# A change to a kernel

A Trainium2 kernel in raw Bass for eight cores. Each change is traced through the code before it is run; then its result is given, and at the end why.

## The inputs

From the reference program:

~~~python
kernel_name = 'mk_recurrent_d1_jaxref_1024_638c44'
def setup_inputs(seed: int = 0):
    np.random.seed(seed)
    _w = jnp.asarray
    def _L0_attn_setup():
        import jax, jax.numpy as jnp
        import numpy as np
        D_MODEL = 1024
        N_HEADS = 16
        def get_freqs(seq, n_dim):
            inv = 1.0 / 10000.0 ** (jnp.arange(0, n_dim, 2, dtype=jnp.float32) / n_dim)
            pos = jnp.arange(seq, dtype=jnp.float32)
            return pos[:, None] * inv[None, :]
        def rope(x, freq):
            xf = x.astype(jnp.float32)
            x1 = xf[..., 0::2]
            x2 = xf[..., 1::2]
            cos = jnp.cos(freq)[None, :, None, :]
            sin = jnp.sin(freq)[None, :, None, :]
            r1 = x1 * cos - x2 * sin
            r2 = x1 * sin + x2 * cos
            out = jnp.stack([r1, r2], axis=-1).reshape(x.shape)
            return out.astype(x.dtype)
        key = jax.random.key(seed)
        k1, k2, k3, k4, k5 = jax.random.split(key, 5)
        batch, seq = (2, 2048)
        x = jax.random.normal(k1, (batch, seq, D_MODEL), dtype=jnp.float16)
        scale = jnp.float16(0.02)
        qw = jax.random.normal(k2, (D_MODEL, D_MODEL), dtype=jnp.float16) * scale
        kw = jax.random.normal(k3, (D_MODEL, D_MODEL), dtype=jnp.float16) * scale
        vw = jax.random.normal(k4, (D_MODEL, D_MODEL), dtype=jnp.float16) * scale
        ow = jax.random.normal(k5, (D_MODEL, D_MODEL), dtype=jnp.float16) * scale
        return {'x': x, 'qw': qw, 'kw': kw, 'vw': vw, 'ow': ow}
    _L0_attn_in = _L0_attn_setup()
    def _L0_ffn_setup():
        import jax, jax.numpy as jnp
        import numpy as np
        K = 2
        key = jax.random.key(seed)
        k1, k2, k3, k4 = jax.random.split(key, 4)
        B, S, D, E, O = (4, 2048, 1024, 8, 1024)
        x = jax.random.normal(k1, (B, S, D), dtype=jnp.float32)
        Wg = jax.random.normal(k2, (E, D), dtype=jnp.float32) * 0.02
        We = jax.random.normal(k3, (E, O, D), dtype=jnp.float32) * (1.0 / np.sqrt(D))
        be = jax.random.normal(k4, (E, O), dtype=jnp.float32) * 0.01
        return {'x': x, 'Wg': Wg, 'We': We, 'be': be}
    _L0_ffn_in = _L0_ffn_setup()
    _d = {
        "L0_attn_x": _L0_attn_in["x"],
        "L0_attn_qw": _L0_attn_in["qw"],
        "L0_attn_kw": _L0_attn_in["kw"],
        "L0_attn_vw": _L0_attn_in["vw"],
        "L0_attn_ow": _L0_attn_in["ow"],
        "L0_ffn_Wg": _L0_ffn_in["Wg"],
        "L0_ffn_We": _L0_ffn_in["We"],
        "L0_ffn_be": _L0_ffn_in["be"],
    }
    _x0 = _d["L0_attn_x"]
    _d["L0_attn_x"] = jax.random.normal(jax.random.fold_in(jax.random.key(seed), 1), (16, 2048, 1024), dtype=_x0.dtype)
    del _x0
    return _d
~~~

## The kernel

This version passes the check below. Parts that the changes do not touch are left out, as marked.

~~~python
import contextlib
import numpy as np
import concourse.bass as bass
import concourse.mybir as mybir
from concourse.bass_utils import run_bass_kernel_spmd
F32 = mybir.dt.float32
F16 = mybir.dt.float16
I32 = mybir.dt.int32
ALU = mybir.AluOpType
AF = mybir.ActivationFunctionType
AX = mybir.AxisListType
NCORE = 8
D = 1024
S = 2048
NSEQ = 2
T = NSEQ * S
NT = T // 128
NTS = S // 128
NH = 16
HD = 64
NCH = 8
NE = 8
NQG = 4
NG = T // 512
NSLOT = T * 2 // 128 + NE - 1
NROW = NSLOT * 128
EPS16 = float(np.float16(1e-5))
NHP = NH // 2
VP = 192
XG = 4
NGRP = (NSLOT + XG - 1) // XG
SC = 1.0 / 32.0
# ... lines 33 to 63 stand in the diff
for _lo in (0, 4):
    QK += [(g, pr) for g in range(GA, NG) for pr in range(_lo, _lo + 4)]
USE = [8 * i for i in range(GA)] + [8 * GA + 4 * i for i in range(6)]
# ... lines 67 to 71 left out
def _turn(slot, pos, t, gated=True):
    TURNS.setdefault((slot, pos), []).append((t, gated))
    if gated:
# ... lines 75 to 102 left out
for _i, _g in enumerate((1,) + STAT_ORDER):
    for _t in range(4 * _g, 4 * _g + 4):
        RC[_t] = 5 + _i
TURN_SEQ = [(t, True) for t in range(4)]
# ... lines 107 to 114 left out
GATE_SEQ = [t for g in GATE_ORDER for t in range(4 * g, 4 * g + 4)]
# ... lines 116 to 131 left out
N = len(STEPS)
NI = N // 2
# ... lines 134 to 136 left out
def make_plan():
# ... lines 138 to 144 left out
    def qk_atoms(gps):
        return [("qk", (gp, ab, c)) for gp in gps for ab in range(2)
                for c in range(NCH)]
    for i, g in enumerate(range(GA, NG)):
        front += v_atoms(g)
        front += qk_atoms(range(8 * GA + 4 * i, 8 * GA + 4 * i + 4))
    front += qk_atoms(range(8 * GA + 12, 64))
    front.append(("fdone", 0))
# ... lines 153 to 171 stand in the diff
        lastu[4 * (hu // NHP) + qg] = u
    def load(n):
        w = 512 - first_col(STEPS[n][3], STEPS[n][4])
# ... lines 175 to 178 left out
    for i in range(NI):
# ... lines 180 to 182 left out
        act.append(a0 + a1 + (1.7 if tail else 0.0))
        pe.append(p0 + p1)
    quota = [0.0] * NI
    def spread(lo_i, hi_i, n):
        lo, hi = 0.0, 20.0
        for _ in range(60):
            lam = (lo + hi) / 2
            got = sum(max(0.0, (lam * act[i] - pe[i]) / 0.216)
                      for i in range(lo_i, hi_i))
            lo, hi = (lam, hi) if got < n else (lo, lam)
        for i in range(lo_i, hi_i):
# ... lines 194 to 200 stand in the diff
    g_last = False
    credit = 0.0
    seen = set()
    a_next = 0
# ... lines 205 to 211 stand in the diff
    gated = []
    zs_at = {}
# ... lines 214 to 238 stand in the diff
        plan.append((kind, j))
        if kind in ("half0", "begin"):
# ... lines 241 to 271 stand in the diff
    def act_ops(i, most):
        done = 0
        for x in list(gated):
            k, stage, at = x
            if stage == 3:
                if at < i:
                    plan.append(("zs", k))
                    zs_at[k] = i
                    gated.remove(x)
                    try_gather(i)
            elif at < i or stage > 0:
# ... lines 283 to 289 stand in the diff
        if due_x is not None:
            plan.append(("tailx", due_x))
            due_x = None
        act_ops(i, 4 if len(gated) > 3 else 2)
        if i < NI:
            credit += quota[i]
        while credit >= 1.0 and (units or open_) and i < NI:
# ... lines 297 to 327 left out
    try_aload(NI)
    k = NI + 1
    while units or open_:
# ... lines 331 to 334 left out
            try_aload(k)
            continue
        put(k, open_.pop(0))
# ... lines 338 to 349 stand in the diff
for _kind, _j in PLAN:
    _u = unit_of(_kind, _j)
    if _u is not None and _u not in UID:
# ... lines 353 to 360 stand in the diff
        MOE_N[_j[:2]] = len(MOE_N)
def bank(*u):
    return UID[u] % 2, UID[u] // 2
def build_nc():
    nc = bass.Bass("TRN2", target_bir_lowering=False)
    x_h = nc.dram_tensor("x_c", [T, D], F16, kind="ExternalInput").ap()
    qw_h = nc.dram_tensor("qw", [D, D], F16, kind="ExternalInput").ap()
    kw_h = nc.dram_tensor("kw", [D, D], F16, kind="ExternalInput").ap()
    vw_h = nc.dram_tensor("vw", [D, D], F16, kind="ExternalInput").ap()
    ow_h = nc.dram_tensor("ow", [D, D], F16, kind="ExternalInput").ap()
    wg_h = nc.dram_tensor("wg", [NE, D], F32, kind="ExternalInput").ap()
# ... lines 372 to 380 left out
    out_h = nc.dram_tensor("out_c", [T, D], F32, kind="ExternalOutput").ap()
    we16 = nc.dram_tensor("we16", [16, 128, NE * 512], F16,
                          kind="Internal").ap()
    q_sp = nc.dram_tensor("q_sp", [NSEQ, 4, 2, 128, S], F16,
                          kind="Internal").ap()
    k_sp = nc.dram_tensor("k_sp", [NSEQ, 4, 2, 128, S], F16,
                          kind="Internal").ap()
    v_sp = nc.dram_tensor("v_sp", [NSEQ, NHP, 128, NTS, VP], F16,
                          kind="Internal").ap()
# ... lines 390 to 396 stand in the diff
            nc.sbuf_tensor(name, shape, dt))[:]
        AR = sbt("AR", [128, 102400], F16)
        ar0 = nc.sbuf_base - 204800
        def c16(off, cols):
            return AR[:, off // 2:off // 2 + cols]
        def c32(off, cols):
            return AR[:, off // 2:off // 2 + 2 * cols].bitcast(F32)
# ... lines 404 to 431 left out
        kT = [c16(65536, 2048), c16(79872, 2048)]
        qT = [c16(69632, 2048), c16(83968, 2048)]
        vS = [c16(73728, NTS * VP), c16(88064, NTS * VP)]
        expb = [c16(94208 + 2048 * i, 1024) for i in range(4)]
        att = [c16(102400 + 1024 * i, 512) for i in range(2)]
        wmTs = c16(104448, 256)
        at2 = [c32(196608 + 2048 * i, 512) for i in range(2)]
        lnb = c32(200704, 512)
        rb = c32(202752, 512)
        xsT = [c16(188416, 4096), c16(180224, 4096)]
# ... lines 442 to 460 stand in the diff
        cap = sbt("cap", [128, 128], F16)
        wgT = sbt("wgT", [128, NCH * 24], F16)
# ... lines 463 to 470 stand in the diff
        r8 = [sbt("r8_%d" % i, [128, 8], F32) for i in range(8)]
        rts = sbt("rts", [1, NSLOT + 1], F32)
        warm = sbt("warm", [128, 4], F32)
        bst = sbt("bst", [128, 48], F32)
        mv = sbt("mv", [128, 2 * NT], F32)
        mvh = sbt("mvh", [128, 2 * NT], F16)
        mneg = sbt("mneg", [128, NT], F32)
        s16 = sbt("s16", [128, NT], F16)
        r16 = sbt("r16", [128, NT], F16)
        rcp = sbt("rcp", [128, NT], F32)
# ... lines 481 to 489 left out
        w132 = sbt("w132", [128, NT], F32)
        w232 = sbt("w232", [128, NT], F32)
# ... lines 492 to 494 left out
        PC6 = ctx.enter_context(nc.psum_tensor("PC6", [128, 512], F32))[:]
        PC7 = ctx.enter_context(nc.psum_tensor("PC7", [128, 512], F32))[:]
        PCs = [PC6, PC7]
        t6 = PC6.bitcast(F16)
        t7 = PC7.bitcast(F16)
        one = lambda n: ctx.enter_context(nc.semaphore(n))
        ring = lambda n, k: [one("%s%d" % (n, i)) for i in range(k)]
# ... lines 502 to 506 left out
        s_zer, s_one, s_cap, s_von = (one("s_zer"), one("s_one"),
                                      one("s_cap"), one("s_von"))
        s_wgs, s_wgp, s_wgt = one("s_wgs"), one("s_wgp"), one("s_wgt")
        s_bn, s_xc, s_rc, s_xn = (one("s_bn"), one("s_xc"), one("s_rc"),
                                  one("s_xn"))
        s_s16, s_sqr = one("s_s16"), one("s_sqr")
        s_tp, s_tev = one("s_tp"), one("s_tev")
        s_gate, s_gev, s_v, s_vev = (one("s_gate"), one("s_gev"),
                                     one("s_v"), one("s_vev"))
        s_qk, s_rope, s_add = one("s_qk"), one("s_rope"), one("s_add")
        s_rv, s_msk, s_cnt, s_route = (one("s_rv"), one("s_msk"),
# ... lines 518 to 530 stand in the diff
                                          one("s_pve"))
        s_ln, s_rb, s_att = one("s_ln"), one("s_rb"), one("s_att")
        s_cmb, s_sig, s_zs, s_ot = (one("s_cmb"), ring("s_sig", 3),
                                    one("s_zs"), one("s_ot"))
        s_mm, s_ev = ring("s_mm", 2), ring("s_ev", 2)
        d3 = lambda a: a.rearrange("q (t e) -> q t e", e=8)
        bc = lambda a: a.unsqueeze(2).broadcast_to([128, NT, 8])
        pair = lambda a, lo, hi: a.rearrange("q (hh c) -> q hh c",
                                             hh=2)[:, :, lo:hi]
        rows = lambda t: slice(t * 128, (t + 1) * 128)
# ... lines 541 to 553 left out
            b = 2 if g == 6 else (0 if g == 7 else g % 2)
            return xnT[b][:, c * 512:(c + 1) * 512]
        def ev(e, *u):
# ... lines 557 to 565 stand in the diff
            for t in range(1, 4):
                e.dma_start(xtile(t), x_h[rows(t), :]).then_inc(sx0[t], 16)
# ... lines 568 to 605 left out
            for kind, j in PLAN:
# ... lines 607 to 623 left out
                elif kind == "wm" and j[0] == 1:
                    for hf in range(2):
# ... lines 626 to 630 left out
                        ).then_inc(swm, 16)
# ... lines 632 to 650 left out
                elif kind == "moe" and j[2] == NCH - 1:
                    t, half = j[0], j[1]
                    n = MOE_N[(t, half)]
                    if t % XG == XG - 1 or t == NSLOT - 1:
                        x = half * NGRP + t // XG + 2
                        b, k = bank("moe", t, half)
                        e.wait_ge(s_mm[b], k + 1)
# ... lines 658 to 664 stand in the diff
                        e.dma_start(wcol[x][:, :], we16[x, :, :]
                                    ).then_inc(swe, 16)
# ... lines 667 to 696 stand in the diff
        def load_x(e, g):
            e.dma_start(
                xn[:, 4 * g * D:4 * (g + 1) * D].rearrange(
# ... lines 700 to 740 left out
        def load_xs(e, x):
            g = x % NGRP
            n = min(XG * 128, NROW - g * XG * 128)
# ... lines 744 to 747 left out
        def load_a(e, a):
            b, gi = a % 2, A_GROUP[a]
            s, tg = gi // 4, gi % 4
            last = max(u for u, un in enumerate(UNITS)
                       if un[1] // NHP == s and un[2] == tg)
# ... lines 753 to 761 stand in the diff
                        ).then_inc(saT[b], 16)
        def gpsimd_prog(e):
# ... lines 764 to 766 left out
            e.dma_start(be16s[0:8, :], be_h[:, :]).then_inc(sbe, 16)
# ... lines 768 to 785 left out
            bound = e.to_reg(NROW - 1)
            e.wait_ge(s_pos, 1)
            e.wait_ge(szf, 16)
            for t in range(NT):
                for pi in (pos1i, pos2i):
                    e.indirect_dma_start(
# ... lines 792 to 795 left out
                        bounds_check=bound, oob_is_err=False
                    ).then_inc(ssc[t // 4], 16)
            e.wait_ge(s_zix, 1)
            for x in range(NE):
                e.indirect_dma_start(
# ... lines 801 to 804 left out
                    bounds_check=bound, oob_is_err=False
# ... lines 806 to 818 left out
            ev(e, "tr", 31, 0)
            cast_in(4)
            ev(e, "v", 31, 0)
            ev(e, "v", 31, 1)
# ... lines 823 to 826 left out
            ev(e, "qk", 51, 0)
            ev(e, "qk", 51, 1)
# ... lines 829 to 842 stand in the diff
                    ev(e, "moe", NSLOT - 1, 1)
                    for i in range(4):
                        e.wait_ge(sys_[i], 16 * len(range(i, 2 * NSLOT, 4)))
# ... lines 846 to 874 stand in the diff
        def vector_prog(e):
            e.memset(ones16[:, :], 1.0).then_inc(s_one)
# ... lines 877 to 885 left out
            def centre(lo, hi):
# ... lines 887 to 896 left out
                e.tensor_scalar(s16[:, lo:hi], mk[:, 1, :], EPS16, None,
                                op0=ALU.add).then_inc(s_s16)
                e.wait_ge(s_bn, nb[0])
                for t in range(lo, hi):
                    e.tensor_scalar(xtile(t), xtile(t), mneg[:, t:t + 1],
                                    None, op0=ALU.add).then_inc(s_xc)
# ... lines 903 to 914 left out
            def gate_sum(q):
                g = GATE_ORDER[q]
                e.wait_ge(s_gate, 4 * (q + 1))
                e.tensor_reduce(
# ... lines 919 to 921 left out
                    axis=AX.X, op=ALU.add).then_inc(s_gev)
            def turned_by(gp, ab, PG):
                src = PG.unsqueeze(1).broadcast_to([128, 2, 512])
# ... lines 925 to 941 left out
            def rope(gp):
                PG = PA if gp % 2 == 0 else PB
# ... lines 944 to 957 left out
            e.tensor_copy(wgs[0:8, 0:D], wgf[0:8, :]).then_inc(s_wgs)
# ... lines 959 to 962 left out
            e.tensor_copy(wgs[0:8, D:2 * D], wgr[0:8, :]).then_inc(s_wgs)
# ... lines 964 to 975 left out
            def done(ins):
# ... lines 977 to 980 left out
            def top(lg, oh, vmax, sel):
# ... lines 982 to 1008 left out
            def place():
# ... lines 1010 to 1039 left out
                for oh, pi, pf in ((oh1, pos1i, w1t), (oh2, pos2i, w2t)):
# ... lines 1041 to 1048 left out
                    else:
                        e.tensor_copy(pi[:, :], pf[:, :]).then_inc(s_pos)
# ... lines 1051 to 1072 left out
                done(e.tensor_reduce(
                    rts[0:1, 0:NSLOT],
                    rte[0:1, :].rearrange("q (i e) -> q i e", e=8),
                    axis=AX.X, op=ALU.add))
                e.wait_ge(s_rv, nv[0])
                done(e.tensor_scalar(rts[0:1, 0:NSLOT], rts[0:1, 0:NSLOT],
                                     float(NE - 1), 512.0, op0=ALU.min,
                                     op1=ALU.mult))
                e.wait_ge(s_rv, nv[0])
# ... lines 1082 to 1091 stand in the diff
                                ).then_inc(s_w)
                e.wait_ge(s_w, 1)
                e.reciprocal(w1t[:, :], dent[:, :]).then_inc(s_w)
# ... lines 1095 to 1099 left out
                e.tensor_copy(w132[:, :], w116[:, :]).then_inc(s_w)
                e.wait_ge(s_w, 6)
                e.tensor_copy(w232[:, :], w216[:, :]).then_inc(s_w)
                e.tensor_tensor(d3(wm32[:, :]), d3(oh1), bc(w132[:, :]),
                                op=ALU.mult).then_inc(s_w)
                e.wait_ge(s_w, 8)
                e.tensor_tensor(d3(l2a[:, :]), d3(oh2), bc(w232[:, :]),
                                op=ALU.mult).then_inc(s_w)
# ... lines 1108 to 1129 left out
            e.tensor_scalar(cap[:, :], tri[:, :], 65504.0, None,
                            op0=ALU.mult).then_inc(s_cap)
# ... lines 1132 to 1134 left out
            for kind, j in PLAN:
                if kind == "tr":
# ... lines 1137 to 1139 left out
                    e.tensor_copy(xnT_of(t), (t6, t7)[b].rearrange(
                        "p (c n) -> p c n", c=NCH)).then_inc(s_ev[b])
                elif kind == "v" and j[2] == NCH - 1:
# ... lines 1143 to 1150 left out
                    ).then_inc(s_ev[b])
                elif kind == "qk" and j[2] == NCH - 1:
# ... lines 1153 to 1157 left out
                    turned_by(gp, ab, PCs[b]).then_inc(s_ev[b])
# ... lines 1159 to 1162 left out
                elif kind == "wm":
# ... lines 1164 to 1166 left out
                    e.tensor_copy(wmTs[:, 128 * hf:128 * hf + 128],
                                  (t6, t7)[b][:, 0:128]).then_inc(s_ev[b])
# ... lines 1169 to 1192 left out
                elif kind == "moe" and j[2] == NCH - 1:
                    t, half = j[0], j[1]
                    b, k = bank("moe", t, half)
# ... lines 1196 to 1198 left out
                    if n >= 4:
                        e.wait_ge(sys_[n % 4], 16 * (n // 4))
                    e.wait_ge(s_mm[b], k + 1)
# ... lines 1202 to 1248 stand in the diff
                                  for t in range(4 * g, 4 * g + 4)])}
            def root(lo, hi):
                e.wait_ge(s_s16, RC[lo])
# ... lines 1252 to 1259 left out
            def turned():
                t, gated = TURN_SEQ[ti[0]]
                ti[0] += 1
                e.wait_ge(s_tp, ti[0])
                src = t6.rearrange("p (c n) -> p c n", c=NCH)
                if t < 16 or not gated:
                    e.copy(xnT_of(t), src).then_inc(s_tev)
# ... lines 1267 to 1269 left out
            def v_out(i):
                g, tt, half = i // 8, (i // 2) % 4, i % 2
# ... lines 1272 to 1320 left out
            for kind, j in PLAN:
# ... lines 1322 to 1348 left out
                elif kind == "act":
                    k, stage = j
                    y1, y2 = y1b[y1_slot(k)], y2b[y2_slot(k)]
                    if stage == 0:
                        e.wait_ge(s_cmb, CMB_N[k])
                        e.activation(y2[:, :], y1[:, :], AF.Exp,
                                     scale=-1.0).then_inc(s_sig[0])
                    elif stage == 1:
                        e.wait_ge(s_sig[0], CMB_N[k])
                        e.activation(y2[:, :], y2[:, :], AF.Ln,
                                     bias=1.0).then_inc(s_sig[1])
                    else:
                        e.wait_ge(s_sig[1], CMB_N[k])
                        e.activation(y2[:, :], y2[:, :], AF.Exp,
                                     scale=-1.0).then_inc(s_sig[2])
        def tensor_prog(e):
            ti = [0]
            turn_no = {}
            def turn():
                t, gated = TURN_SEQ[ti[0]]
# ... lines 1369 to 1378 left out
            def gate(t):
                q, tt = GATE_SEQ.index(t) // 4, t % 4
# ... lines 1381 to 1430 left out
            for slot in range(GA):
                for p in range(16):
                    if p < 8 and slot > 0:
                        v_half(4 * slot + p // 2, p % 2)
                    elif p >= 8:
# ... lines 1436 to 1441 left out
                        PG = PA if gp % 2 == 0 else PB
# ... lines 1443 to 1472 left out
            def unit(kind, a, half):
                b, k = bank(kind, a, half)
                if k > 0:
                    e.wait_ge(s_ev[b], k)
                elif b == 0:
                    e.wait_ge(s_tev, len(TURN_SEQ))
                else:
                    e.wait_ge(s_zix, 1)
                return b
            reg = rv = None
            for kind, j in PLAN:
# ... lines 1484 to 1564 left out
                elif kind == "moe":
                    t, half, c = j
                    if c == 0:
# ... lines 1568 to 1571 left out
                        elif t == 0:
                            e.wait_ge(swe, 128)
# ... lines 1574 to 1582 left out
                    tt = t % XG
                    mi = e.matmul(
                        PCs[b][:, :],
                        xb[:, c * 512 + tt * 128:c * 512 + (tt + 1) * 128],
# ... lines 1587 to 1590 left out
                    if c == NCH - 1:
                        mi.then_inc(s_mm[b])
# ... lines 1593 to 1622 stand in the diff
                                  c * 512 + (tt + 1) * 128],
                        owS[:, c * D + half * 512:
                            c * D + (half + 1) * 512],
# ... lines 1626 to 1685 left out
    return out.reshape(16, S, D).astype(np.float32, copy=False)
~~~

## The check

Each version is built for the chip and then run in the instruction-level simulator with its race detector on. The run must end, and the outputs must be finite and agree with the reference within bounds. A version can fail by a data race, a semaphore race, a deadlock, NaN or inf, wrong values, a read of memory that it has not written, or a refusal by the build. The simulator fills memory that was never written with NaN and refuses most reads of bytes that still belong to an earlier tile. The race detector takes semaphore waits and drains, with what follows from them, as order. Queue order serves between TensorE's matmuls and transposes, except in the row-tile case below; on another engine it does not order a compute instruction's write after an earlier compute instruction's read, whatever the distance. It also counts as data races, when nothing orders them, two engines on one PSUM bank and 32-partition quadrant, reads included; two matmuls from different row tiles of one tiling mode into one bank and quadrant; and two Pool instructions in which different Q7 cores both read or both write the same 16 partitions, the cores being counted from each operand's start partition. A wait on an engine's compute instruction covers its earlier compute instructions. Most reads of SBUF or PSUM bytes last written under another tensor's name are refused, padding included.

## Change 1, to the kernel above

~~~diff
--- before.py
+++ after.py
@@ -33,31 +33,43 @@
 GA = 5
 POOL_ADDS = 28
 FRONT_TO = 100
-OUT_FROM = 284
-OA_IN = 9
+OUT_FROM = 278
+OA_IN = 12
 LAND = 5
-LAST_ITEMS = 4
-ITEMS = ([(t, (0,)) for t in range(NTS)] + [(t, (1,)) for t in range(NTS)]
-         + [(t, (0, 1)) for t in range(NTS, NT)])
+LAST_ITEMS = 8
+ITEMS = [(t, 0) for t in range(NTS)]
+A_GROUP = [0, 1, 2, 3]
+A_LAST = [3, 7, 11, 15]
+for _g in range(NQG):
+    ITEMS += [(t, 1) for t in range(4 * _g, 4 * _g + 4)]
+    A_LAST.append(len(ITEMS) - 1)
+    ITEMS += [(t + NTS, half) for t in range(4 * _g, 4 * _g + 4)
+              for half in range(2)]
+    A_LAST.append(len(ITEMS) - 1)
+    A_GROUP += [_g, _g + NQG]
 NIT = len(ITEMS)
-NHALF = 2 * NTS
-NY1H, NY2H, NYF = 13, 7, 6
-A_GROUP = (0, 1, 2, 3, 0, 1, 2, 3, 4, 5, 6, 7)
+A_OF = [next(a for a in range(12) if k <= A_LAST[a]) for k in range(NIT)]
+STASH = [k for k in range(NIT) if ITEMS[k][0] >= NTS and ITEMS[k][1] == 0]
+ZQ = [[k for x in zip(range(NTS), STASH) for k in x],
+      [k for k in range(NTS, NIT) if k not in STASH]]
 W_LATE = [2 * c + 1 for c in range(NCH)]
+def z_order(k):
+    return (0, ZQ[0].index(k)) if k in ZQ[0] else (1, ZQ[1].index(k))
 def y1_slot(k):
-    if k < NTS:
-        return k % 7
-    return (k - NTS + 7) % NY1H if k < NHALF else NY1H + (k - NHALF) % NYF
+    ph, n = z_order(k)
+    return 5 + n % 18 if ph else n % 5
 def y2_slot(k):
-    if k < NTS:
-        return k % 3
-    return (k - NTS + 3) % NY2H if k < NHALF else NY2H + (k - NHALF) % NYF
+    ph, n = z_order(k)
+    return 4 + n % 12 if ph else n % 4
+def fa_slot(k):
+    return STASH.index(k) % 6
 def ot_slot(k):
-    return k % 2 if k < NHALF else 2 + (k - NHALF) % 3
+    return k % 2 if k < NTS else 2 + (k - NTS) % 5
 def xt_slot(k):
-    return k % 4 if k < NHALF else 4 + k % 2
-def before(slot, k):
-    return [i for i in range(k) if slot(i) == slot(k)]
+    return k % 2 if k < NTS else 2 + (k - NTS) % 6
+Z_ALL = ZQ[0] + ZQ[1]
+def before(slot, k, seq=tuple(range(NIT))):
+    return [i for i in seq[:seq.index(k)] if slot(i) == slot(k)]
 def after(slot, k):
     return next((i for i in range(k + 1, NIT) if slot(i) == slot(k)), None)
 QK = [(g, pr) for g in range(GA) for pr in range(8)]
@@ -153,19 +165,18 @@
     def m_unit(j, half):
         return [("moe", (j, half, c)) for c in range(NCH)]
     def o_unit(k):
-        return [("o", (k, half, c)) for half in ITEMS[k][1]
-                for c in range(NCH)]
+        return [("o", (k, c)) for c in range(NCH)]
     moe = [m_unit(j, 0) for j in range(NSLOT)] + [[("half0", 0)]]
+    due = {15 + (56 * k) // OA_IN: k for k in range(OA_IN)}
     for j in range(NSLOT):
         moe.append(m_unit(j, 1))
-        if j >= 18 and (j - 18) % 6 == 0 and (j - 18) // 6 < OA_IN:
-            moe.append(o_unit((j - 18) // 6))
+        if j in due:
+            moe.append(o_unit(due[j]))
     moe.append([("begin", 0)])
     outs = [o_unit(k) for k in range(OA_IN, NIT)]
-    g_units = [[("g", (k, half)) for k in r for half in ITEMS[k][1]]
-               for r in (range(NHALF), range(NHALF, NIT))]
-    n_moe = sum(len(b) for b in moe) + 2 * OA_IN
-    n_outs = sum(len(b) for b in outs) + 2 * NT - 2 * OA_IN
+    g_units = [[("g", k) for k in q] for q in ZQ]
+    n_moe = sum(len(b) for b in moe) + 32
+    n_outs = sum(len(b) for b in outs) + 32
     blocks = [[x] for x in front] + moe + outs
     lastu = {}
     for u, (v, hu, qg, n0, n1) in enumerate(UNITS):
@@ -194,7 +205,7 @@
             quota[i] = max(0.0, (lo * act[i] - pe[i]) / 0.216)
     spread(0, FRONT_TO, len(front))
     spread(FRONT_TO, OUT_FROM, n_moe)
-    spread(OUT_FROM, NI, n_outs - 16 * LAST_ITEMS)
+    spread(OUT_FROM, NI, n_outs - 8 * LAST_ITEMS)
     plan = []
     units = list(blocks)
     open_ = []
@@ -205,7 +216,9 @@
     o_done = -1
     a_at = {}
     y_at = {}
-    y_next = [0, NTS, NHALF]
+    y_todo = [list(q) for q in ZQ]
+    s_todo = list(STASH)
+    s_at = {}
     tb_done = -1
     due_x = None
     due_b = []
@@ -214,25 +227,33 @@
     def try_aload(i):
         nonlocal a_next
         while ("half0" in seen and a_next < len(A_GROUP)
-               and (a_next < 2 or o_done >= 4 * (a_next - 2) + 3)
+               and (a_next < 2 or o_done >= A_LAST[a_next - 2])
                and tb_done >= lastu[A_GROUP[a_next]]):
             plan.append(("aload", a_next))
             a_at[a_next] = i
             a_next += 1
     def try_gather(i):
-        for x, (mark, end) in enumerate((("half0", NTS), ("begin", NHALF),
-                                         ("begin", NIT))):
-            while mark in seen and y_next[x] < end:
-                k = y_next[x]
-                if x == 1 and y_next[0] < NTS:
+        for x, mark in enumerate(("half0", "begin")):
+            while mark in seen and y_todo[x]:
+                k = y_todo[x][0]
+                u1 = before(y1_slot, k, Z_ALL)[-1:]
+                u2 = before(y2_slot, k, Z_ALL)[-1:]
+                if any(u not in zs_at for u in u1 + u2):
                     break
-                if any(u > o_done for u in before(y1_slot, k)[-1:]):
+                if any(u > o_done for u in u1 if u not in STASH):
                     break
-                if any(u not in zs_at for u in before(y2_slot, k)[-1:]):
+                if any(zs_at[u] >= i - 1 for u in u1 if u in STASH):
                     break
                 plan.append(("gather", k))
                 y_at[k] = i
-                y_next[x] += 1
+                y_todo[x].pop(0)
+        while "begin" in seen and s_todo:
+            k = s_todo[0]
+            if any(u > o_done for u in before(fa_slot, k, STASH)[-1:]):
+                break
+            plan.append(("sload", k))
+            s_at[k] = i
+            s_todo.pop(0)
     def put(i, atom):
         nonlocal o_done
         kind, j = atom
@@ -241,31 +262,33 @@
             seen.add(kind)
             try_aload(i)
             try_gather(i)
-        if kind == "g" and j[1] == ITEMS[j[0]][1][-1]:
-            gated.append([j[0], 0, i])
-        if kind == "o" and j[1:] == (ITEMS[j[0]][1][-1], NCH - 1):
+        if kind == "g":
+            gated.append([j, 0, i])
+        if kind == "o" and j[1] == NCH - 1:
             o_done = j[0]
             try_gather(i)
     def ready(unit, i):
         if unit[0][0] != "o":
             return True
         k = unit[0][1][0]
-        a = k // 4
+        a = A_OF[k]
+        if k in STASH:
+            return (a in a_at and a_at[a] <= i - 4
+                    and s_at.get(k, i) <= i - 4)
         return (a in a_at and a_at[a] <= i - 4
                 and zs_at.get(k, i) < i)
     def choose(i):
         nonlocal g_last
         if not g_last and len(gated) < 6:
             for q in g_units:
-                if q and y_at.get(q[0][1][0], i) <= i - LAND:
+                if q and y_at.get(q[0][1], i) <= i - LAND:
                     g_last = True
                     return [q.pop(0)]
         g_last = False
-        for x in range(min(3, len(units))):
+        for x in range(min(16, len(units))):
             if ready(units[x], i):
-                if x and units[x][0][0] == "o":
-                    break
-                if any(b[0][0] == "o" for b in units[:x])                         and units[x][0][0] == "begin":
+                if any(b[0][0] == "o" for b in units[:x]) \
+                        and units[x][0][0] in ("begin", "o"):
                     break
                 return units.pop(x)
         return None
@@ -283,7 +306,7 @@
                 while x[1] < 3 and done < most:
                     plan.append(("act", (k, x[1])))
                     x[1], x[2] = x[1] + 1, i
-                    done += len(ITEMS[k][1])
+                    done += 1
     for i in range(NI + 1):
         if i < NI:
             plan.append(("S", i))
@@ -338,12 +361,14 @@
         try_aload(k)
     return plan
 def unit_of(kind, j):
-    if kind in ("v", "qk", "moe", "o"):
+    if kind in ("v", "qk", "moe"):
         return (kind, j[0], j[1])
+    if kind == "o":
+        return (kind, j[0], 0)
     if kind in ("tr", "wm"):
         return (kind, j[0], 0)
     if kind == "g":
-        return (kind, j[0], j[1])
+        return (kind, j, 0)
     return None
 PLAN = make_plan()
 UID = {}
@@ -353,8 +378,8 @@
         UID[_u] = len(UID)
 MOE_N, CMB_N, ZS_N = {}, {}, {}
 for _kind, _j in PLAN:
-    if _kind == "g" and _j[1] == ITEMS[_j[0]][1][-1]:
-        CMB_N[_j[0]] = len(CMB_N) + 1
+    if _kind == "g":
+        CMB_N[_j] = len(CMB_N) + 1
     if _kind == "zs":
         ZS_N[_j] = len(ZS_N) + 1
     if _kind == "moe" and _j[2] == 0:
@@ -390,7 +415,10 @@
     at_sp = nc.dram_tensor("at_sp", [NSEQ, D, S], F16, kind="Internal").ap()
     wmT_sp = nc.dram_tensor("wmT_sp", [NE, T], F16, kind="Internal").ap()
     xs_sp = nc.dram_tensor("xs_sp", [NROW, D], F16, kind="Internal").ap()
-    y_sp = nc.dram_tensor("y_sp", [NROW, D], F32, kind="Internal").ap()
+    y_sp = nc.dram_tensor("y_sp", [2 * NROW, 512], F32,
+                          kind="Internal").ap()
+    zs_sp = nc.dram_tensor("zs_sp", [NTS * 128, 512], F32,
+                           kind="Internal").ap()
     ctx = contextlib.ExitStack()
     with ctx:
         sbt = lambda name, shape, dt: ctx.enter_context(
@@ -442,19 +470,17 @@
         ysb = [c32(172032 + 2048 * i, 512) for i in range(4)]
         owS = c16(0, 8192)
         aT = [c16(32768 + 8192 * i, 4096) for i in range(2)]
-        y1b = ([c32(106496 + 2048 * i, 512) for i in range(7)]
-               + [c32(16384 + 2048 * i, 512) for i in range(6)]
-               + [c32(147456 + 8192 * i, 1024) for i in range(6)])
-        y2b = ([c32(120832, 512)]
-               + [c32(126976 + 2048 * i, 512) for i in range(2)]
-               + [c32(28672 + 2048 * i, 512) for i in range(2)]
-               + [c32(131072 + 2048 * i, 512) for i in range(2)]
-               + [c32(151552 + 8192 * i, 1024) for i in range(6)])
-        ot = ([c32(139264 + 2048 * i, 512) for i in range(2)]
-              + [c32(49152 + 4096 * i, 1024) for i in range(3)])
-        xt = ([c16(143360 + 1024 * i, 512) for i in range(4)]
-              + [c16(61440 + 2048 * i, 1024) for i in range(2)])
-        wmT2 = [c16(122880, S)[0:8, :], c16(135168, S)[0:8, :]]
+        y1b = ([c32(106496 + 2048 * i, 512) for i in range(5)]
+               + [c32(147456 + 2048 * i, 512) for i in range(18)])
+        y2b = ([c32(116736 + 2048 * i, 512) for i in range(4)]
+               + [c32(16384 + 2048 * i, 512) for i in range(8)]
+               + [c32(131072 + 2048 * i, 512) for i in range(4)])
+        fab = [c32(184320 + 2048 * i, 512) for i in range(6)]
+        ot = ([c32(124928 + 2048 * i, 512) for i in range(2)]
+              + [c32(49152 + 2048 * i, 512) for i in range(5)])
+        xt = ([c16(129024 + 1024 * i, 512) for i in range(2)]
+              + [c16(59392 + 1024 * i, 512) for i in range(6)])
+        wmT2 = c16(139264, T)[0:8, :]
         tri = sbt("tri", [128, 128], F16)
         idn = sbt("idn", [128, 128], F16)
         ones16 = sbt("ones16", [128, 128], F16)
@@ -463,8 +489,7 @@
         be16s = sbt("be16s", [8, D], F16)
         pos1i = sbt("pos1i", [128, NT], I32)
         pos2i = sbt("pos2i", [128, NT], I32)
-        hix = [[sbt("hix%d%d" % (x, h), [128, NT], I32) for h in range(2)]
-               for x in range(2)]
+        hix = [sbt("hix%d" % x, [128, NT], I32) for x in range(2)]
         eidx = sbt("eidx", [1, NSLOT + 1], I32)
         tili = sbt("tili", [128, 8], I32)
         zidx = sbt("zidx", [128, 8], I32)
@@ -518,13 +543,13 @@
                                        one("s_cnt"), one("s_route"))
         s_pos, s_zix = one("s_pos"), one("s_zix")
         s_edt, s_w, s_wm = one("s_edt"), one("s_w"), one("s_wm")
-        swm, swm2, sow, swe = (one("swm"), ring("swm2_", 2), one("sow"),
-                               one("swe"))
+        swm, swm2, sow, swe = one("swm"), one("swm2"), one("sow"), one("swe")
         ssc, swe2 = ring("ssc", 8), one("swe2")
         skv, sat = ring("skv", 2), ring("sat", 2)
         sxs, sys_, sy = (ring("sxs", 2), ring("sys", 4),
-                         ring("sy", NY2H + NYF))
-        saT, sxt, so = ring("saT", 2), ring("sxt", 6), ring("so", 5)
+                         ring("sy", 16))
+        saT, sxt, so = ring("saT", 2), ring("sxt", 8), ring("so", 7)
+        ssp, sfa = ring("ssp", 5), ring("sfa", 6)
         s_hix = one("s_hix")
         s_sc, s_ex, s_cau, s_pv, s_pve = (one("s_sc"), one("s_ex"),
                                           one("s_cau"), one("s_pv"),
@@ -557,9 +582,8 @@
             b, k = bank(*u)
             e.wait_ge(s_ev[b], k + 1)
         def item(k):
-            t, halves = ITEMS[k]
-            c0 = 512 * halves[0]
-            return t, halves, slice(c0, c0 + 512 * len(halves))
+            t, half = ITEMS[k]
+            return t, half, slice(512 * half, 512 * half + 512)
         def sync_prog(e):
             e.dma_start(xtile(0), x_h[rows(0), :]).then_inc(sx0[0], 16)
             e.dma_start(idn[:, :], idn_h[:, :]).then_inc(sidn, 16)
@@ -658,7 +682,7 @@
                         if x < 2 * NGRP:
                             load_xs(e, x)
                     ev(e, "moe", t, half)
-                    e.dma_start(y_sp[rows(t), half * 512:half * 512 + 512],
+                    e.dma_start(y_sp[rows(half * NSLOT + t), :],
                                 ysb[n % 4][:, :]).then_inc(sys_[n % 4], 16)
                     if half == 0 and t % 6 == 2 and t // 6 < NCH:
                         x = W_LATE[t // 6]
@@ -667,30 +691,44 @@
                 elif kind == "half0":
                     ev(e, "moe", NSLOT - 1, 0)
                     e.wait_ge(swm, 32)
-                    e.dma_start(wmT2[0], wmT_sp[:, 0:S]
-                                ).then_inc(swm2[0], 16)
-                    for k in range(4):
+                    e.dma_start(wmT2[0:8, :], wmT_sp[:, :]
+                                ).then_inc(swm2, 16)
+                    for k in range(2):
                         load_xt(e, k)
                 elif kind == "begin":
                     ev(e, "moe", NSLOT - 1, 1)
-                    e.dma_start(wmT2[1], wmT_sp[:, S:T]
-                                ).then_inc(swm2[1], 16)
-                    for k in range(NHALF, NHALF + 2):
+                    for k in range(NTS, NTS + 6):
                         load_xt(e, k)
-                elif kind == "o" and j[1:] == (ITEMS[j[0]][1][-1], NCH - 1):
+                elif kind == "zs" and j in STASH:
+                    e.wait_ge(s_zs, ZS_N[j])
+                    e.dma_start(zs_sp[rows(ITEMS[j][0] - NTS), :],
+                                y1b[y1_slot(j)][:, :]
+                                ).then_inc(ssp[y1_slot(j)], 16)
+                elif kind == "sload":
+                    fb = fa_slot(j)
+                    for u in before(fa_slot, j, STASH)[-1:]:
+                        ev(e, "o", u, 0)
+                    if j == STASH[0]:
+                        for i in range(5):
+                            e.wait_ge(ssp[i], 16 * len(
+                                [k for k in STASH if y1_slot(k) == i]))
+                    e.dma_start(fab[fb][:, :],
+                                zs_sp[rows(ITEMS[j][0] - NTS), :]
+                                ).then_inc(sfa[fb], 16)
+                elif kind == "o" and j[1] == NCH - 1:
                     k = j[0]
-                    t, halves, cs = item(k)
+                    t, half, cs = item(k)
                     ob = ot_slot(k)
                     e.wait_ge(s_ot, k + 1)
                     e.dma_start(out_h[rows(t), cs], ot[ob][:, :]
                                 ).then_inc(so[ob], 16)
                     if after(xt_slot, k) is not None:
                         load_xt(e, after(xt_slot, k))
-            for ob in range(5):
+            for ob in range(7):
                 e.wait_ge(so[ob], 16 * len([k for k in range(NIT)
                                             if ot_slot(k) == ob]))
         def load_xt(e, k):
-            t, halves, cs = item(k)
+            t, half, cs = item(k)
             xb = xt_slot(k)
             e.dma_start(xt[xb][:, :], x_h[rows(t), cs]
                         ).then_inc(sxt[xb], 16)
@@ -753,9 +791,7 @@
             for p in range(2):
                 e.wait_ge(sat[p], 16 * len(range(p, last + 1, 2)))
             if a >= 2:
-                k = 4 * (a - 2) + 3
-                for half in ITEMS[k][1]:
-                    ev(e, "o", k, half)
+                ev(e, "o", A_LAST[a - 2], 0)
             e.dma_start(aT[b].rearrange("k (c q) -> k c q", c=NCH),
                         at_sp[s, :, tg * 512:(tg + 1) * 512].rearrange(
                             "(c k) q -> k c q", k=128)
@@ -829,14 +865,13 @@
             cast_in(12)
             cast_in(14)
             bound2 = e.to_reg(2 * NROW - 1)
-            y_half = y_sp.rearrange("r (h d) -> (r h) d", h=2)
             for kind, j in PLAN:
                 if kind == "half0":
                     ev(e, "moe", NSLOT - 1, 0)
                     e.dma_start(owS.rearrange("k (c n) -> k c n", c=NCH),
                                 ow_h.rearrange("(c k) n -> k c n", k=128)
                                 ).then_inc(sow, 16)
-                    e.wait_ge(s_hix, 4)
+                    e.wait_ge(s_hix, 2)
                     for i in range(4):
                         e.wait_ge(sys_[i], 16 * len(range(i, NSLOT, 4)))
                 elif kind == "begin":
@@ -846,29 +881,33 @@
                 elif kind == "aload":
                     load_a(e, j)
                 elif kind == "gather":
-                    t, halves, cs = item(j)
-                    for u in before(y1_slot, j)[-1:]:
-                        for half in ITEMS[u][1]:
-                            ev(e, "o", u, half)
-                    for u in before(y2_slot, j)[-1:]:
+                    t, half, cs = item(j)
+                    for u in before(y1_slot, j, Z_ALL)[-1:]:
+                        if u in STASH:
+                            e.wait_ge(ssp[y1_slot(u)], 16 * (1 + len(
+                                [i for i in before(y1_slot, u, Z_ALL)
+                                 if i in STASH])))
+                        else:
+                            ev(e, "o", u, 0)
+                    for u in before(y2_slot, j, Z_ALL)[-1:]:
                         e.wait_ge(s_zs, ZS_N[u])
                     for x, yb in ((0, y1b[y1_slot(j)]),
                                   (1, y2b[y2_slot(j)])):
-                        if len(halves) == 2:
-                            src, ix, top = y_sp, (pos1i, pos2i)[x], bound
+                        if half == 0:
+                            src, ix = y_sp[0:NROW, :], (pos1i, pos2i)[x]
                         else:
-                            src, ix, top = y_half, hix[x][halves[0]], bound2
+                            src, ix = y_sp, hix[x]
                         e.indirect_dma_start(
                             out=yb[:, :], out_offset=None, in_=src[:, :],
                             in_offset=bass.IndirectOffsetOnAxis(
                                 ap=ix[:, t:t + 1], axis=0),
-                            bounds_check=top, oob_is_err=False
+                            bounds_check=(bound, bound2)[half],
+                            oob_is_err=False
                         ).then_inc(sy[y2_slot(j)], 16)
-                elif kind == "o" and j[1:] == (ITEMS[j[0]][1][-1], NCH - 1):
+                elif kind == "o" and j[1] == NCH - 1:
                     k = j[0]
                     ob, xb = ot_slot(k), xt_slot(k)
-                    for half in ITEMS[k][1]:
-                        ev(e, "o", k, half)
+                    ev(e, "o", k, 0)
                     e.wait_ge(sxt[xb], 16 * (len(before(xt_slot, k)) + 1))
                     e.tensor_add(ot[ob][:, :], ot[ob][:, :], xt[xb][:, :]
                                  ).then_inc(s_ot)
@@ -1082,10 +1121,8 @@
                 e.tensor_copy(eidx[0:1, 0:NSLOT], rts[0:1, 0:NSLOT]
                               ).then_inc(s_route)
                 for x, pf in ((0, w1t), (1, w2t)):
-                    for h in range(2):
-                        e.tensor_scalar(hix[x][h][:, :], pf[:, :], 2.0,
-                                        float(h), op0=ALU.mult, op1=ALU.add
-                                        ).then_inc(s_hix)
+                    e.tensor_scalar(hix[x][:, :], pf[:, :], float(NROW),
+                                    None, op0=ALU.add).then_inc(s_hix)
             def weigh():
                 e.wait_ge(s_edt, 1)
                 e.tensor_scalar(dent[:, :], edt[:, :], 1.0, None, op0=ALU.add
@@ -1202,47 +1239,45 @@
                     e.tensor_copy(ysb[n % 4][:, :], PCs[b][:, :]
                                   ).then_inc(s_ev[b])
                 elif kind == "g":
-                    k, half = j
-                    t, halves, cs = item(k)
-                    b, m = bank("g", k, half)
-                    h0 = 512 * halves.index(half)
-                    hs = slice(h0, h0 + 512)
+                    k = j
+                    t, half, cs = item(k)
+                    b, m = bank("g", k, 0)
                     y1, y2 = y1b[y1_slot(k)], y2b[y2_slot(k)]
-                    if h0 == 0:
-                        e.wait_ge(sy[y2_slot(k)],
-                                  32 * (len(before(y2_slot, k)) + 1))
+                    e.wait_ge(sy[y2_slot(k)],
+                              32 * (len(before(y2_slot, k, Z_ALL)) + 1))
                     e.wait_ge(s_mm[b], m + 1)
                     e.scalar_tensor_tensor(
-                        y1[:, hs], y1[:, hs], w132[:, t:t + 1],
+                        y1[:, :], y1[:, :], w132[:, t:t + 1],
                         PCs[b][:, :], op0=ALU.mult, op1=ALU.add
                     ).then_inc(s_ev[b])
-                    if half == halves[-1]:
-                        for x in halves:
-                            ev(e, "g", k, x)
-                        e.scalar_tensor_tensor(
-                            y1[:, :], y2[:, :], w232[:, t:t + 1],
-                            y1[:, :], op0=ALU.mult, op1=ALU.add
-                        ).then_inc(s_cmb)
+                    ev(e, "g", k, 0)
+                    e.scalar_tensor_tensor(
+                        y1[:, :], y2[:, :], w232[:, t:t + 1],
+                        y1[:, :], op0=ALU.mult, op1=ALU.add
+                    ).then_inc(s_cmb)
                 elif kind == "zs":
                     y1, y2 = y1b[y1_slot(j)], y2b[y2_slot(j)]
                     e.wait_ge(s_sig[2], CMB_N[j])
                     e.tensor_mul(y1[:, :], y1[:, :], y2[:, :]
                                  ).then_inc(s_zs)
-                elif kind == "o" and j[2] == NCH - 1:
-                    k, half = j[0], j[1]
-                    t, halves, cs = item(k)
-                    b, m = bank("o", k, half)
-                    h0 = 512 * halves.index(half)
-                    hs = slice(h0, h0 + 512)
+                elif kind == "o" and j[1] == NCH - 1:
+                    k = j[0]
+                    b, m = bank("o", k, 0)
                     ob = ot_slot(k)
-                    if h0 == 0:
+                    if k in STASH:
+                        fb = fa_slot(k)
+                        zt = fab[fb]
+                        e.wait_ge(sfa[fb], 16 * (
+                            len(before(fa_slot, k, STASH)) + 1))
+                    else:
+                        zt = y1b[y1_slot(k)]
                         e.wait_ge(s_zs, ZS_N[k])
-                        n = len(before(ot_slot, k))
-                        if n >= 1:
-                            e.wait_ge(so[ob], 16 * n)
+                    n = len(before(ot_slot, k))
+                    if n >= 1:
+                        e.wait_ge(so[ob], 16 * n)
                     e.wait_ge(s_mm[b], m + 1)
-                    e.tensor_mul(ot[ob][:, hs], PCs[b][:, :],
-                                 y1b[y1_slot(k)][:, hs]).then_inc(s_ev[b])
+                    e.tensor_mul(ot[ob][:, :], PCs[b][:, :], zt[:, :]
+                                 ).then_inc(s_ev[b])
         def scalar_prog(e):
             XC = {t: i + 1 for i, t in enumerate(
                 list(range(8)) + [t for g in STAT_ORDER
@@ -1593,30 +1628,27 @@
                         e.free_register(e.to_reg(rv * 2))
                         e.free_register(reg)
                 elif kind == "g":
-                    k, half = j
-                    t = ITEMS[k][0]
-                    b = unit("g", k, half)
-                    if k == 0:
+                    k = j
+                    t, half, cs = item(k)
+                    b = unit("g", k, 0)
+                    if k == ZQ[0][0]:
                         e.wait_ge(sbe, 16)
-                        e.wait_ge(swm2[0], 16)
-                    elif k == NHALF and half == 0:
-                        e.wait_ge(swm2[1], 16)
+                        e.wait_ge(swm2, 16)
                     e.matmul(PCs[b][:, :],
-                             wmT2[t // NTS][0:8, (t % NTS) * 128:
-                                            (t % NTS) * 128 + 128],
-                             be16s[0:8, half * 512:(half + 1) * 512],
+                             wmT2[0:8, t * 128:(t + 1) * 128],
+                             be16s[0:8, cs],
                              start=True, stop=True).then_inc(s_mm[b])
                 elif kind == "o":
-                    k, half, c = j
-                    t, halves, cs = item(k)
-                    a, tt = k // 4, t % 4
+                    k, c = j
+                    t, half, cs = item(k)
+                    a, tt = A_OF[k], t % 4
                     if c == 0:
-                        unit("o", k, half)
+                        unit("o", k, 0)
                         if k == 0:
                             e.wait_ge(sow, 16)
-                        if k % 4 == 0 and half == halves[0]:
+                        if a == 0 or k == A_LAST[a - 1] + 1:
                             e.wait_ge(saT[a % 2], 16 * (a // 2 + 1))
-                    b = bank("o", k, half)[0]
+                    b = bank("o", k, 0)[0]
                     mi = e.matmul(
                         PCs[b][:, :],
                         aT[a % 2][:, c * 512 + tt * 128:
~~~

### Trace

1. The diff in its order, alterations only.
- Constants: `OUT_FROM` 278, `OA_IN` 12. All items become half-width (512 columns). New `A_GROUP`, `A_LAST`, `A_OF`, `STASH`, `ZQ`, and new slot functions for y1, y2, fa, ot and xt.
- Plan: `o_unit(k)` has 8 atoms, `due` places 12 output units inside the second MoE half, `try_gather` also emits `sload`, `choose` looks 16 units ahead.
- Ids: `unit_of`, `CMB_N`.
- DRAM: `y_sp` becomes [2*NROW, 512]; `zs_sp` is new.
- SBUF: `y1b` 23 slots, `y2b` 16, `fab` 6, `ot` 7, `xt` 8, one `wmT2`; `hix` drops to two tensors.
- Semaphores: `swm2` single, `sy` 16, `sxt` 8, `so` 7, `ssp` 5, `sfa` 6.
- Sync: row layout of the `y_sp` store, `half0`/`begin` loads, `zs` store, `sload`.
- Pool: gather waits and sources. Vector: `hix`, g, o. TensorE: g, o.

2. Address map. `owS` 0-16384, `y2b[4:12]` 16384-32768, `aT` 32768-49152, `ot[2:7]` 49152-59392, `xt[2:8]` 59392-65536, `y1b[0:5]` 106496-116736, `y2b[0:4]` 116736-124928, `ot[0:2]` 124928-129024, `xt[0:2]` 129024-131072, `y2b[12:16]` 131072-139264, `wmT2` 139264-147456, `y1b[5:23]` 147456-184320, `fab` 184320-196608, then `at2` at 196608. These pieces do not overlap one another. They do meet `ysb` (172032-180224) and `xsT` (180224-196608). Only phase 1 and `fab` touch those, and both come after `begin`, where sync and Pool wait on `ev("moe", NSLOT - 1, 1)`, Pool also on all `sys_`. Closed. The bytes used between `half0` and `begin` are 106496-131072 and 139264-147456, the same ranges that the old buffers used at that stage.

3. Row layout. NSLOT = 4096*2/128 + 7 = 71 and NROW = 9088. Half 0 stores to rows 0-9087 and half 1 to rows 9088-18175 through `rows(half * NSLOT + t)`. The gather reads `y_sp[0:NROW, :]` with `pos1i`/`pos2i`, or the whole tensor with position + 9088. The largest index, 18175, is exact in fp32, and `bound2` is 18175. Two `s_hix` increments meet `e.wait_ge(s_hix, 2)`. Do phase-0 gathers see all of half 0? `sys_` is awaited over `range(i, NSLOT, 4)`, which covers them.

4. Combination step. Vector's `ev(e, "g", k, 0)` orders the second `scalar_tensor_tensor` after the first, and the first `sy` wait is 32, two gathers of 16. The ScalarE stages use `CMB_N[k]`, keyed by k, which fits. Operands are legal: at most one PSUM input in each Vector instruction and none on Pool.

5. Phase order by hand. `STASH` is the 16 half-0 items of token tiles 16-31. `ZQ[0]` alternates: n = 0 item 0, n = 1 S0, n = 2 item 1, n = 3 S1, up to n = 30 item 15 and n = 31 S15. `y1_slot` is n % 5 there. Middle trip: n = 9 is S4 in slot 4, n = 14 is item 7 in slot 4, n = 19 is S9, n = 24 is item 12, n = 29 is S14. Slot 4 therefore carries three stashes, S4, S9 and S14, and slot 1 carries n = 1, 11, 21, 31, ending with S15 after n = 26, item 13.

6. The `ssp` reuse wait. For n = 14 the predecessor is S4 and the wait is 16*(1 + 0) = 16 on `ssp[4]`; for n = 24 it is 32. Each store waits `s_zs` for its own item, and the next store of that slot lies two reuses later, behind Pool's wait. No ambiguous increment appears here.

7. When may S14 be gathered? Its y1 predecessor is item 12, not in `STASH`, so `if any(u > o_done for u in u1 if u not in STASH): break` needs `o_done >= 12`. S15 needs `o_done >= 13`. Which output units precede `begin`? `due` holds k = 0..11, at j = 15 + (56*k)//12, the last at j = 15 + 51 = 66, under 71. `outs` starts at item `OA_IN` = 12 and stands after `("begin", 0)` in `blocks`.

8. Could `choose`, with its 16-unit window, lift item 12 over `begin`? It walks from x = 0 and takes the first ready unit. MoE units and `begin` are always ready, since `ready` returns True for anything but "o". A scan that reaches `begin` either pops it or breaks because an "o" stands before it. No later unit is reached first. So `o_done` is at most 11 when `begin` is put, and neither S14 nor S15 has been gathered, much less given a `zs`.

9. What does `put` do at `begin`? It appends `begin`, adds it to `seen`, and calls `try_gather(i)`. The gather loop over `half0` stops at S14 or earlier. Then `while "begin" in seen and s_todo:` takes `k = STASH[0]`; `before(fa_slot, k, STASH)` is empty, so `("sload", S0)` is appended at once. No condition looks at `zs_at` of the stashed items. The plan therefore holds `sload` S0 ahead of `zs` S14 and `zs` S15.

10. Sync at that `sload`: since `j == STASH[0]`, it runs `e.wait_ge(ssp[i], 16 * len([k for k in STASH if y1_slot(k) == i]))` for i = 0..4. For i = 4 the target is 48. The three increments come from the `zs` stores of S4, S9 and S14. The only instructions that increment `ssp` are on sync, in the branch `elif kind == "zs" and j in STASH`, and S14's copy stands later in the same program, since sync walks `PLAN` in order. At best `ssp[4]` is 32. For i = 1, which is reached first, the target is 64 and S15's store is also later: at most 48.

11. Can anything else raise those counts? S14's store needs sync to pass the wait; no other engine writes `ssp`. Sync stops for good. Its output stores and x loads stop too, so Pool and Vector run dry on `sxt` and `so`.

12. Does something fail sooner? The Python planner itself proceeds: item 12 follows `begin`, `o_done` reaches 12 and 13, and S14 and S15 are then gathered in the plan. Semaphores grow by 17 in all; the full count is partly in omitted lines. Omitted plan lines 297-327 do not alter the order within `put`.

13. Weighing: the address map, row indices and slot waits close. The sync wait on `ssp[1]` and `ssp[4]` for increments that sync itself issues later is independent of timing and is met on every schedule, just after `begin`. The forecast is a hang.

Verdict before the run: it deadlocks (chance of passing: 4 in 100).

### Result

The version deadlocked.

~~~text
DeadlockException: Deadlock detected!
simulate(): machine quiescent with 5 timeline(s) still parked — deadlock:
  Core 0: SP waits for an instruction of its own.
  Core 0: SP is stuck at I-19344 (EventSemaphore, just after kernel.py:733): ssp1 (Sem218) is 48 and must be >= 64. SP I-19400 (DMACopy, kernel.py:704) would add 16, but comes 56 instructions after this wait, on the same engine.
  Core 0: PE is stuck at I-16733 (EventSemaphore, just before kernel.py:1637): s_ev0 (Sem245) is 135 and must be >= 136. DVE I-2605 (TensorTensor, kernel.py:1279) would add 1, but comes 2 instructions after I-2603, where DVE is stuck; 40 more instructions would add to it.
  Core 0: ACT is stuck at I-5712 (EventSemaphore, just before kernel.py:1365): s_sc (Sem229) is 570 and must be >= 571. PE I-16743 (Matmult, kernel.py:1534) would add 1, but comes 10 instructions after I-16733, where PE is stuck; 69 more instructions would add to it.
  Core 0: DVE is stuck at I-2603 (EventSemaphore, just before kernel.py:1279): so0 (Sem210) is 96 and must be >= 112. SP I-19355 (DMACopy, kernel.py:723) would add 16, but comes 11 instructions after I-19344, where SP is stuck; 1 more instruction would add to it.
  Core 0: PL is stuck at I-18119 (EventSemaphore, just before kernel.py:912): s_ev0 (Sem245) is 135 and must be >= 136. DVE I-2605 (TensorTensor, kernel.py:1279) would add 1, but comes 2 instructions after I-2603, where DVE is stuck; 40 more instructions would add to it.
~~~

## Trying a fix

Steps 9 to 11 found this: SP at I-19344 needs `ssp1` at 64, has 48, and I-19400 comes later on SP. A repair must plan each `sload` after its own `zs` and wait for that store alone; a planner condition for all sixteen would needlessly delay S0.

~~~diff
--- before.py
+++ after.py
@@ -250,4 +250,6 @@
         while "begin" in seen and s_todo:
             k = s_todo[0]
+            if k not in zs_at:
+                break
             if any(u > o_done for u in before(fa_slot, k, STASH)[-1:]):
                 break
@@ -709,8 +711,7 @@
                     for u in before(fa_slot, j, STASH)[-1:]:
                         ev(e, "o", u, 0)
-                    if j == STASH[0]:
-                        for i in range(5):
-                            e.wait_ge(ssp[i], 16 * len(
-                                [k for k in STASH if y1_slot(k) == i]))
+                    e.wait_ge(ssp[y1_slot(j)], 16 * (1 + len(
+                        [i for i in before(y1_slot, j, Z_ALL)
+                         if i in STASH])))
                     e.dma_start(fab[fb][:, :],
                                 zs_sp[rows(ITEMS[j][0] - NTS), :]
~~~

Every counted store now precedes its `sload` on SP. A later store on the same `ssp` follows Pool's wait for the earlier one, so its increment is ordered after the counted ones. `act_ops` calls `try_gather` after each `zs`, so delayed loads still get planned. The risk is a fault after `begin` that the deadlock hid, in the half-width output phase or the left-out tail of the planner; the printed buffers and counts close. Chance of passing: 84 in 100.

The patched version passed the check.

The run confirms that the `ssp` waits of SP and Pool are met and nothing behind them fails; the patched version was not run on a chip. The patch cures the fault and keeps the spill through `zs_sp`. It gives up only the single up-front wait. The new wait is not for the item's own store alone, as the try put it: its count also covers the earlier stores of that y1 slot, which Pool's gathers have already waited for. For S0 to S5 the printed planner already put the `zs` first, since item 8 is output before `begin` and its gather needs the `zs` of S5. So for the load that hung, the second hunk removes the fault, and the first states the order that it relies on. Neither hunk was run alone.

## Why change 1 failed

A sequencer that waits for a count which its own later instruction supplies never gets there: SP walks `PLAN` in order, and both the stash stores and the stash loads are its work. Before the change no item was spilled. The product stayed in its y1 slot until its output, so no such wait existed. A chip would hang too.

The trace in hindsight. The forecast was right, by the real cause. Steps 9 to 11 decided it: `sload` S0 at `begin`, targets of 64 and 48, no other source of increments. Step 12's "Semaphores grow by 17 in all" holds when recounted from the printed rings: `swm2` 2 to 1, `sy` 13 to 16, `sxt` 6 to 8, `so` 5 to 7, plus `ssp` 5 and `sfa` 6, a net growth of 17. Step 11 errs about Pool, without effect on the verdict: the message has Pool waiting on `s_ev0` behind DVE, not on `sxt`. Step 2's list of the bytes used between `half0` and `begin` is incomplete: `owS` and `aT`, which the change does not move, are in use there too. Step 12 rested partly on left-out plan lines 297-327. The first result settles that doubt: the planner finished and the build went through. The patched version's pass bears out the closures of step 13.

To carry over. When a change makes one queue both store and reload through a spill buffer, count the increments issued before each wait in that queue's own order, and check that the planner cannot emit the reload before the stores it waits for.
